# Feed-forward tail of the layer: second z transpose moved into the first MLP half, with the ScalarE and VectorE hand-offs rearranged to match

A Trainium2 kernel in raw Bass, reviewed for correctness before it was run.

## The reference

~~~python
import numpy as np
import jax
import jax.numpy as jnp
def _softmax(x, axis=-1):
    return jax.nn.softmax(x, axis=axis)
def _gelu(x):
    return jax.nn.gelu(x, approximate=True)
def _silu(x):
    return jax.nn.silu(x)
def _sigmoid(x):
    return jax.nn.sigmoid(x)
def _layernorm(x, axis=-1, eps=1e-5):
    m = jnp.mean(x, axis=axis, keepdims=True)
    v = jnp.var(x, axis=axis, keepdims=True)
    return (x - m) / jnp.sqrt(v + eps)
def _scatter_add(tgt, idx, src, axis=0):
    return tgt.at[idx].add(src)
def _segment_sum(src, seg, n):
    return jax.ops.segment_sum(src, seg, n)
kernel_name = 'mk_metaformer_d1_conv_nhwc384_1a5eb8'
def setup_inputs(seed: int = 0):
    np.random.seed(seed)
    _w = jnp.asarray
    def _rec_inputs():
        import jax
        import jax.numpy as jnp
        _gk = jax.random.key(seed)
        x = -0.0005963 + 1.001 * jax.random.normal(jax.random.fold_in(_gk, 1), (8, 32, 32, 384), jnp.float32)
        return x
    x = _rec_inputs()
    def _L0_conv_setup():
        import jax, jax.numpy as jnp
        import numpy as np
        B, H, W, DIM = (8, 32, 32, 384)
        HEAD_DIM = 32
        NUM_HEADS = DIM // HEAD_DIM
        ATTN_DIM = NUM_HEADS * HEAD_DIM
        GP_NUM = 20
        key = jax.random.key(seed)
        k1, k2, k3, k4 = jax.random.split(key, 4)
        x = jax.random.normal(k1, (B, H, W, DIM), dtype=jnp.float32)
        W_qkv = jax.random.normal(k2, (DIM, 3 * ATTN_DIM), dtype=jnp.float32) * DIM ** (-0.5)
        gp_w = jax.random.normal(k3, (GP_NUM, DIM), dtype=jnp.float32) * DIM ** (-0.5)
        t_param = jnp.ones((1,), dtype=jnp.float32)
        W_proj = jax.random.normal(k4, (ATTN_DIM, DIM), dtype=jnp.float32) * ATTN_DIM ** (-0.5)
        return {'x': x, 'W_qkv': W_qkv, 'gp_w': gp_w, 't_param': t_param, 'W_proj': W_proj}
    _L0_conv_all = _L0_conv_setup()
    _L0_conv_in = {k: v for k, v in _L0_conv_all.items() if k in ('W_qkv', 'gp_w', 't_param', 'W_proj', )}
    del _L0_conv_all
    def _L0_ffn_setup():
        import jax, jax.numpy as jnp
        import numpy as np
        D_MODEL = 384
        D_FF = 1536
        key = jax.random.key(seed)
        k_x, k1, k2, k3, k4 = jax.random.split(key, 5)
        std = 0.02
        return {'x': jax.random.normal(k_x, (16, 2048, D_MODEL), dtype=jnp.float32), 'c_fc_1': std * jax.random.normal(k1, (1536, 32), dtype=jnp.float32), 'c_fc_2': std * jax.random.normal(k2, (1, 12), dtype=jnp.float32), 'c_proj_1': std * jax.random.normal(k3, (32, 1536), dtype=jnp.float32), 'c_proj_2': std * jax.random.normal(k4, (12, 1), dtype=jnp.float32)}
    _L0_ffn_all = _L0_ffn_setup()
    _L0_ffn_in = {k: v for k, v in _L0_ffn_all.items() if k in ('c_fc_1', 'c_fc_2', 'c_proj_1', 'c_proj_2', )}
    del _L0_ffn_all
    return {
        "x": x,
        "L0_conv_W_qkv": _L0_conv_in["W_qkv"],
        "L0_conv_gp_w": _L0_conv_in["gp_w"],
        "L0_conv_t_param": _L0_conv_in["t_param"],
        "L0_conv_W_proj": _L0_conv_in["W_proj"],
        "L0_ffn_c_fc_1": _L0_ffn_in["c_fc_1"],
        "L0_ffn_c_fc_2": _L0_ffn_in["c_fc_2"],
        "L0_ffn_c_proj_1": _L0_ffn_in["c_proj_1"],
        "L0_ffn_c_proj_2": _L0_ffn_in["c_proj_2"],
    }
def reference(x, L0_conv_W_qkv, L0_conv_gp_w, L0_conv_t_param, L0_conv_W_proj, L0_ffn_c_fc_1, L0_ffn_c_fc_2, L0_ffn_c_proj_1, L0_ffn_c_proj_2):
    import jax
    import jax.numpy as jnp
    def _L0_conv_ref(x, W_qkv, gp_w, t_param, W_proj):
        import jax, jax.numpy as jnp
        import numpy as np
        B, H, W, DIM = (8, 32, 32, 384)
        HEAD_DIM = 32
        NUM_HEADS = DIM // HEAD_DIM
        ATTN_DIM = NUM_HEADS * HEAD_DIM
        GP_NUM = 20
        b, h, w, c = x.shape
        n = h * w
        scale = HEAD_DIM ** (-0.5)
        qkv = x.reshape(b, n, c) @ W_qkv
        q, k, v = jnp.split(qkv, 3, axis=-1)
        q = q.reshape(b, n, NUM_HEADS, HEAD_DIM).transpose(0, 2, 1, 3)
        k = k.reshape(b, n, NUM_HEADS, HEAD_DIM).transpose(0, 2, 1, 3)
        v = v.reshape(b, n, NUM_HEADS, HEAD_DIM).transpose(0, 2, 1, 3)
        attn = jax.nn.softmax(jnp.einsum('bhnd,bhmd->bhnm', q, k) * scale, axis=-1)
        gp = gp_w.reshape(NUM_HEADS, GP_NUM, HEAD_DIM)
        t = jax.nn.softplus(t_param)[0]
        gw = jax.nn.softmax(jnp.einsum('bhnd,hmd->bhnm', q, gp) / t, axis=-1)
        group_weight = jnp.einsum('bhnm,bhkm->bhnk', gw, gw)
        attn = attn * group_weight
        attn = attn / (attn.sum(axis=2, keepdims=True) + 1e-08)
        out = jnp.einsum('bhnm,bhmd->bhnd', attn, v)
        out = out.transpose(0, 2, 1, 3).reshape(b, h, w, ATTN_DIM)
        return out @ W_proj
    def _L0_ffn_ref(x, c_fc_1, c_fc_2, c_proj_1, c_proj_2):
        import jax, jax.numpy as jnp
        import numpy as np
        D_MODEL = 384
        D_FF = 1536
        w_fc = jnp.kron(c_fc_1, c_fc_2)
        w_proj = jnp.kron(c_proj_1, c_proj_2)
        h = x @ w_fc.T
        h = jax.nn.gelu(h, approximate=False)
        out = h @ w_proj.T
        return out
    def _gn(v, G=32, eps=1e-5):
        B_, H_, W_, C_ = v.shape
        g = v.reshape(B_, H_, W_, G, C_ // G)
        m = jnp.mean(g, axis=(1, 2, 4), keepdims=True)
        s = jnp.var(g, axis=(1, 2, 4), keepdims=True)
        return ((g - m) / jnp.sqrt(s + eps)).reshape(v.shape)
    def _ln_c(v, eps=1e-6):
        m = jnp.mean(v, axis=-1, keepdims=True)
        s = jnp.var(v, axis=-1, keepdims=True)
        return (v - m) / jnp.sqrt(s + eps)
    def _ln_t(v, eps=1e-5):
        m = jnp.mean(v, axis=-1, keepdims=True)
        s = jnp.var(v, axis=-1, keepdims=True)
        return (v - m) / jnp.sqrt(s + eps)
    def _to_tokens(v):
        B_, H_, W_, C_ = v.shape
        return v.reshape(B_, H_ * W_, C_)
    def _from_tokens(t, like):
        return t.reshape(like.shape)
    x = x + _L0_conv_ref(_ln_c(x), L0_conv_W_qkv, L0_conv_gp_w, L0_conv_t_param, L0_conv_W_proj)
    t = _to_tokens(x)
    t = t + _L0_ffn_ref(_ln_t(t), L0_ffn_c_fc_1, L0_ffn_c_fc_2, L0_ffn_c_proj_1, L0_ffn_c_proj_2)
    x = _from_tokens(t, x)
    return x
_drawn_inputs = setup_inputs
def setup_inputs(seed=0):
    import zlib
    import numpy as np
    out = dict(_drawn_inputs(seed))
    spreads = {}
    factors = {'L0_conv_gp_w': 8.0,
     'L0_ffn_c_fc_1': 8.0,
     'L0_ffn_c_fc_2': 8.0,
     'L0_ffn_c_proj_1': 8.0,
     'L0_ffn_c_proj_2': 8.0}
    for name, (base, spread) in spreads.items():
        noise = np.random.default_rng([zlib.crc32(name.encode()), seed]).standard_normal(out[name].shape)
        drawn = base * np.exp(spread * noise) if base else spread * noise
        out[name] = jnp.asarray(drawn.astype(out[name].dtype))
    for name, factor in factors.items():
        out[name] = (out[name] * factor).astype(out[name].dtype)
    return out
~~~

## The kernel before

This version passed the check below.

Parts that the change does not touch are left out, as marked.

~~~python
from contextlib import ExitStack
import concourse.bass as bass
from concourse import mybir
F32 = mybir.dt.float32
F32R = mybir.dt.float32r
ALU = mybir.AluOpType
ACT = mybir.ActivationFunctionType
X = mybir.AxisListType.X
P = 128
BATCH, TOK, DIM = 8, 1024, 384
HEAD_DIM, GP_NUM, FF = 32, 20, 1536
HEADS = DIM // HEAD_DIM
HG = P // HEAD_DIM
GROUPS = HEADS // HG
KC = DIM // P
TT = TOK // P
CH = 512
NC = TOK // CH
RING = 12
PIECES = 4
PW = TOK // PIECES
KRON = 32
KIN = DIM // KRON
FB = FF // P
NT = HG * TT
SCALE = float(HEAD_DIM) ** -0.5
SPLIT = 3 * HEAD_DIM
AUG = SPLIT + 2
def metaformer_layer(nc, x, w_qkv, w_proj, gp_blocks, t_param, fc1, fc2, p1, p2, out):
    x_t = x.rearrange("b (t p) c -> b t p c", p=P)
    out_t = out.rearrange("b (t p) c -> b t p c", p=P)
    with ExitStack() as ctx:
        def sb(name, shape, dt=F32):
            return ctx.enter_context(nc.sbuf_tensor(name, shape, dt))
        def sem(name):
            return ctx.enter_context(nc.semaphore(name))
        wqkv = sb("wqkv", [P, KC, 3 * DIM])
        wproj = sb("wproj", [P, KC, DIM])
        gpb = sb("gpb", [P, GROUPS, HG * GP_NUM])
        fc1_s = sb("fc1_s", [P, FF], F32R)
        fc2_row = sb("fc2_row", [P, DIM])
        p1_s = sb("p1_s", [P, FB, KRON])
        p2_s = sb("p2_s", [P, DIM])
        ident = sb("ident", [P, P])
        tpar = sb("tpar", [P, 8])
        x_in = sb("x_in", [P, 4, DIM])
        xn_t = sb("xn_t", [P, KC, TOK])
        attn_t = sb("attn_t", [P, GROUPS, TOK])
        z = sb("z", [P, 4, KRON])
# ... lines 50 to 92 left out
        ps = ctx.enter_context(nc.psum_tensor("ps", [P, 8, CH], F32))
# ... lines 94 to 110 left out
        pj_mm, y_ok, y_stat, y_var_ok, y_rstd_ok, z_ok = sem("pj_mm"), sem("y_ok"), sem("y_stat"), sem("y_var_ok"), sem("y_rstd_ok"), sem("z_ok")
        z_tp, zh_ok, zl_ok = sem("z_tp"), sem("zh_ok"), sem("zl_ok")
        h_mm, h_ok, p_mm, p_ev, e_mm, out_ok = sem("h_mm"), sem("h_ok"), sem("p_mm"), sem("p_ev"), sem("e_mm"), sem("out_ok")
        stored = [sem("stored0"), sem("stored1")]
        dve_step, pool_step = sem("dve_step"), sem("pool_step")
# ... lines 116 to 131 left out
        FIRST = [(0, "x", t, 1) for t in range(TT)] + [(0, w, i, 1) for w in ("q", "logit", "k") for i in range(2)]
        PER_BATCH = [len(side_work(g, True)) for g in range(GROUPS)]
        BEFORE = [sum(PER_BATCH[:g]) for g in range(GROUPS)]
# ... lines 135 to 162 left out
        def _(sp):
# ... lines 164 to 168 left out
            for dst, src_ in ((wproj[:, :, :], w_proj), (fc1_raw[:, :], fc1), (fc2_row[:, :], fc2),
                              (p1_s[:, :, :], p1), (p2_s[:, :], p2)):
                sp.dma_start(dst, src_).then_inc(weights_in, 16)
            for c in range(NC):
                sp.sem_inc(stored[c], 1)
            def halves(dram, b, c):
# ... lines 175 to 192 left out
            def restack_qk(u, h):
                if h == 0:
                    sp.wait_ge(k_split, u + 1)
                    stand_alone(sp, "sp")
                sp.wait_ge(st_mm, u * NT * NC - NC * (HG - 1 - h) + 1)
                stand_alone(sp, "sp")
                stack_qk(h)
# ... lines 200 to 241 left out
            def post(b, more):
# ... lines 243 to 245 left out
                if more:
                    for h in range(HG):
                        restack_qk(b * GROUPS + GROUPS, h)
                for c in range(NC):
                    sp.wait_ge(out_ok, b * TT + 4 * c + 5)
                    stand_alone(sp, "sp")
                    sp.dma_start(halves(out_t, b, c), (y, x_in)[c][:, :, :]).then_inc(stored[c], 16)
            run(sp, lambda *a: None, scores, lambda *a: None, post)
            for c in range(NC):
                sp.wait_ge(stored[c], 16 * BATCH + 1)
        @block.gpsimd
        def _(pool):
# ... lines 258 to 322 left out
                    if g == GROUPS - 2 and more and 1 <= m <= 4:
                        x_inverse_std(b + 1, m - 1)
            def post(b, more):
                for c in range(NC):
                    n = b * NC + c
                    pool.wait_ge(y_stat, 4 * n + 4)
                    pool.tensor_tensor(y_var[:, :], y_stats_s[:, :, 7], eps2[:, :], ALU.add).then_inc(y_var_ok, 1)
                    pool.wait_ge(y_var_ok, n + 1)
                    pool.tensor_tensor(y_rstd[:, :], y_var[:, :], minus_half[:, :], ALU.pow).then_inc(y_rstd_ok, 1)
            run(pool, lambda *a: None, scores, products, post)
        @block.scalar
        def _(act):
            act.wait_ge(t_dve, 1)
            act.activation(tpar[:, 2:3], tpar[:, 1:2], ACT.Exp).then_inc(t_exp, 1)
            act.wait_ge(t_exp, 1)
            act.activation(tpar[:, 3:4], tpar[:, 2:3], ACT.Ln, bias=1.0).then_inc(t_act, 1)
            act.sem_inc(av_ev, 1)
            act.preload_act_table_set("natural_log_exp_and_others")
            def side(b, g, more, n, what, part, u):
                bank = side_bank(b, g, n)
                psb = ps[:, 6 + bank, :]
                half = slice(part * CH, (part + 1) * CH)
                if what == "logit":
                    if part == 1:
                        for w in range(2):
                            wait_side(act, side_free, b, g, more, "logit", w)
                        if b is None:
                            act.wait_ge(t_dve, 4)
                        act.activation(gw[:, :, 0:GP_NUM], gw[:, :, 0:GP_NUM], ACT.Exp,
                                       scale=tpar[:, 6:7]).then_inc(g_exp, 1)
                    return
                if what == "lse":
                    return
                act.wait_ge(side_mm[bank], side_count(b, g, n) + 1)
                if what == "x":
                    act.copy(xn_t[:, :, part * P:(part + 1) * P],
                             psb[:, 0:DIM].rearrange("p (k n) -> p k n", k=KC)).then_inc(side_free[bank], 1)
                elif what == "q":
                    if part == 0 and b is not None:
                        act.wait_ge(g_split, u)
                    act.mul(src[:, half], psb, SCALE).then_inc(side_free[bank], 1)
                elif what == "k":
                    act.copy(k_src[:, half], psb).then_inc(side_free[bank], 1)
                elif what == "v":
                    act.copy(v_s[:, half], psb).then_inc(side_free[bank], 1)
                elif what == "g":
                    if part == 0:
                        act.wait_ge(q_split, u)
                    act.copy(src[:, half], psb).then_inc(side_free[bank], 1)
            def take_output(b, g):
                act.wait_ge(av_mm, (b * GROUPS + g + 1) * TT * PIECES)
                act.copy(attn_t[:, g, :], wide(3)).then_inc(av_ev, 1)
            def scores(b, g, more):
                u = b * GROUPS + g
                for i in range(NT):
                    act.wait_ge(s_max, u * NT + i + 1)
                    act.activation(wide(i % 3), wide(i % 3), ACT.Exp, bias=neg_max[:, i:i + 1],
                                   accum_out=row_sum[:, i:i + 1]).then_inc(s_exp, 1)
                    if i == 0 and g > 0:
                        take_output(b, g - 1)
                    if i % TT == TT - 1:
                        h = i // TT
                        act.wait_ge(s_exp, u * NT + i + 1)
                        act.activation(log_sum[:, TT * h:TT * (h + 1)], row_sum[:, TT * h:TT * (h + 1)],
                                       ACT.Ln).then_inc(s_log, 1)
                    between(lambda what: 1 if what == "logit" else -1, i, side, b, g, more, u)
            def products(b, g, more):
                u = b * GROUPS + g
                for i in range(NT):
                    for c in range(NC):
                        act.wait_ge(st_mm, (u * NT + i) * NC + c + 2)
                        if i >= RING and (i - RING) % HG == 0 and c == 0:
                            act.wait_ge(av_mm, (u * TT + (i - RING) // HG + 1) * PIECES)
                        if i == 8 and c == 0 and g == 0:
                            act.wait_ge(stored[0], 16 * b + 1)
                        if i == RING - 2 and c == 0 and (more or g < GROUPS - 1):
                            act.wait_ge(k_split, u + 2)
                        act.activation(attn[:, i % RING, c * CH:(c + 1) * CH], ps[:, c, :],
                                       ACT.Exp).then_inc(st_exp, 1)
            def post(b, more):
                take_output(b, GROUPS - 1)
                act.preload_act_table(ACT.Gelu)
                for c in range(NC):
                    bc = b * NC + c
                    act.wait_ge(z_tp, bc + 1)
                    act.copy(z_s[0:KRON, :], ps[0:KRON, 0, :]).then_inc(zh_ok, 1)
                    act.copy(z_s[2 * KRON:3 * KRON, :], ps[0:KRON, 0, :]).then_inc(zh_ok, 1)
                    for f in range(FB):
                        act.wait_ge(h_mm, bc * FB + f + 1)
                        if f >= 2 * HG:
                            act.wait_ge(p_mm, bc * KC + f // 4 - 1)
                        act.activation(attn[:, f % (2 * HG), 0:CH], ps[:, f % 3, :], ACT.Gelu).then_inc(h_ok, 1)
                    act.wait_ge(p_mm, (bc + 1) * KC)
                    act.copy(mlp_part[:, :], ps[:, 3, :]).then_inc(p_ev, 1)
                act.preload_act_table_set("natural_log_exp_and_others")
            run(act, side, scores, products, post)
        @block.tensor
        def _(pe):
            pe.wait_ge(ident_ok, 1)
            pe.wait_ge(const_ok, 2)
            pe.wait_ge(qkv_in, 16 * 2)
            pe.sem_inc(st_mm, 1)
            pe.sem_inc(gg_mm, 1)
            def side(b, g, more, n, what, part, u, step, steps):
                bank = side_bank(b, g, n)
                psb = ps[:, 6 + bank, :]
                if step == 0 and not (b is None and n < 2):
                    pe.wait_ge(side_free[bank], side_count(b, g, n))
                gn = 0 if b is None else (g + 1) % GROUPS
                if what == "x":
                    pe.wait_ge(xn_ok, (part + 1) if b is None else (b + 1) * TT + part + 1)
                    tile = (x_in, x_late)[part // 4][:, part % 4, :]
                    for k in range(KC):
                        mm = pe.transpose(psb[:, k * P:(k + 1) * P], tile[:, k * P:(k + 1) * P], ident[:, :])
                elif what in ("q", "k"):
                    if what == "q" and part == 0 and gn == 0 and step == 0:
                        for t in (TT - 2, TT - 1):
                            wait_side(pe, side_free, b, g, more, "x", t)
                    col = (what == "k") * DIM + gn * P
                    for k in range(KC * step // steps, KC * (step + 1) // steps):
                        mm = pe.matmul(psb, wqkv[:, k, col:col + P], xn_t[:, k, part * CH:(part + 1) * CH],
                                       start=(k == 0), stop=(k == KC - 1))
                elif what == "v":
                    for i in range(4 * step // steps, 4 * (step + 1) // steps):
                        t = 4 * part + i
                        for k in range(KC):
                            mm = pe.matmul(psb[:, i * P:(i + 1) * P], xn_t[:, k, t * P:(t + 1) * P],
                                           wqkv[:, k, 2 * DIM + g * P:2 * DIM + (g + 1) * P],
                                           start=(k == 0), stop=(k == KC - 1))
                elif what == "logit":
                    w = HG * GP_NUM
                    if part == 0:
                        for half in range(2):
                            wait_side(pe, side_free, b, g, more, "q", half)
                    for i in range(4):
                        t = 4 * part + i
                        mm = pe.matmul(psb[:, i * w:(i + 1) * w], src[:, t * P:(t + 1) * P], gpb[:, gn, :],
                                       start=True, stop=True)
                elif what == "g":
                    if part == 0:
                        pe.wait_ge(g_ok, u)
                    for i in range(4):
                        t = 4 * part + i
                        mm = pe.transpose(psb[:, i * P:(i + 1) * P],
                                          gw[:, HG * t:HG * (t + 1), :].rearrange("p h m -> p (h m)"), ident[:, :])
                elif what == "lse":
                    pe.wait_ge(lse_ok, (u - 1) * HG + part + 1)
                    mm = pe.transpose(psb[0:TT, 0:P], neg_lse[:, TT * part:TT * (part + 1)], ident[:, :])
                if step == steps - 1:
                    mm.then_inc(side_mm[bank], 1)
            def side_steps(b, g, more, i, u):
                for n, (at, what, part, length) in enumerate(side_work(g, more)):
                    if at <= i < at + length:
                        side(b, g, more, n, what, part, u + 1, i - at, length)
            def weigh_values(b, g, more, m, p):
                if m == 0 and p == 0:
                    for n in (len(side_work(g, more)) - 2, len(side_work(g, more)) - 1):
                        pe.wait_ge(side_free[side_bank(b, g, n)], side_count(b, g, n) + 1)
                if p == 0:
                    pe.wait_ge(vc_ok, (b * GROUPS + g) * TT + m + 2)
                for h in range(HG):
                    mm = pe.matmul(wide(3)[HEAD_DIM * h:HEAD_DIM * (h + 1), p * PW:(p + 1) * PW], vc[:, m % 2, h, :],
                                   attn[:, (HG * m + h) % RING, p * PW:(p + 1) * PW],
                                   start=(m == 0 and p % 2 == 0), stop=(m == TT - 1 and p % 2 == 1))
                mm.then_inc(av_mm, 1)
            def scores(b, g, more):
                u = b * GROUPS + g
                for i in range(NT):
                    h, t = i // TT, i % TT
                    if t == 0:
                        pe.wait_ge(stacked[h], (u + 1) * 6 * 16)
                    if i >= 3:
                        pe.wait_ge(s_exp, u * NT + i - 2)
                    elif g > 0 and i == 0:
                        pe.wait_ge(st_exp, u * NT * NC)
                    elif g > 0:
                        pe.wait_ge(a_ok, u * NT + i - 2)
                    for c in range(NC):
                        mm = pe.matmul(ps[:, 2 * (i % 3) + c, :], q_st[0:SPLIT, h, t * P:(t + 1) * P],
                                       k_st[0:SPLIT, h, c * CH:(c + 1) * CH], start=True, stop=True)
                    mm.then_inc(s_mm, 1)
                    if i == 1:
                        if g > 0:
                            for p in range(PIECES):
                                weigh_values(b, g - 1, True, TT - 1, p)
                        else:
                            pe.wait_ge(out_ok, b * TT + 1)
                    if i == 2:
                        pe.wait_ge(av_ev, u + 1)
                    side_steps(b, g, more, i, u)
                side_steps(b, g, more, NT, u)
            def products(b, g, more):
                u = b * GROUPS + g
                pe.wait_ge(s_exp, (u + 1) * NT)
                pe.wait_ge(g_stacked, (u + 1) * 6 * HG * 16)
                def transposed(n):
                    i, c = n // NC, n % NC
                    m, h = i // HG, i % HG
                    if m == 0 and c == 0:
                        pe.wait_ge(lse_in[h], (u + 1) * 32)
                    if i >= 1:
                        pe.wait_ge(st_exp, u * NT * NC + n - 1)
                    pe.matmul(ps[:, c, :], k_st[:, h, m * P:(m + 1) * P], q_st[:, h, c * CH:(c + 1) * CH],
                              start=True, stop=True).then_inc(st_mm, 1)
                def group_weights(i):
                    m, h = i // HG, i % HG
                    if i >= 2:
                        pe.wait_ge(a_ok, u * NT + i - 1)
                    for c in range(NC):
                        mm = pe.matmul(ps[:, 2 + NC * (i % 2) + c, :], ga_st[:, h, m * P:(m + 1) * P],
                                       gb_st[:, h, c * CH:(c + 1) * CH], start=True, stop=True)
                    mm.then_inc(gg_mm, 1)
                transposed(0)
                transposed(1)
                ahead = 2
                for i in range(NT):
                    group_weights(i)
                    target = NC * min(i + (2 if i < 2 else 3 if i < 4 else 4), NT)
                    n = i - HG - 2
                    behind = n >= 0 and n % PIECES == 0
                    while ahead < target - (0 if behind else 1):
                        transposed(ahead)
                        ahead += 1
                    if n >= 0:
                        weigh_values(b, g, more, n // PIECES, n % PIECES)
                    while ahead < target:
                        transposed(ahead)
                        ahead += 1
                for n in range(NT - HG - 2, NT - HG):
                    weigh_values(b, g, more, n // PIECES, n % PIECES)
            def post(b, more):
                def project(c):
                    for i in range(4):
                        t = 4 * c + i
                        for k in range(KC):
                            mm = pe.matmul(ps[:, 4 * c + i, 0:DIM], attn_t[:, k, t * P:(t + 1) * P], wproj[:, k, :],
                                           start=(k == 0), stop=(k == KC - 1))
                        mm.then_inc(pj_mm, 1)
                def transpose_z(c):
                    pe.wait_ge(z_ok, b * NC + c + 1)
                    for i in range(4):
                        mm = pe.transpose(ps[0:KRON, 0, i * P:(i + 1) * P], z[:, i, :], ident[:, :])
                    mm.then_inc(z_tp, 1)
                def mlp(c):
                    bc = b * NC + c
                    pe.wait_ge(zh_ok, 2 * (bc + 1))
                    pe.wait_ge(zl_ok, 2 * (bc + 1))
                    def mlp_out(r):
                        pe.wait_ge(h_ok, bc * FB + 4 * r + 4)
                        for j in range(4):
                            f = 4 * r + j
                            mm = pe.matmul(ps[KRON * j:KRON * (j + 1), 3, :], p1_s[:, f, :],
                                           attn[:, f % (2 * HG), 0:CH], start=(r == 0), stop=(r == FB // 4 - 1))
                        mm.then_inc(p_mm, 1)
                    for f in range(FB):
                        if f >= 3:
                            pe.wait_ge(h_ok, bc * FB + f - 2)
                        pe.matmul(ps[:, f % 3, :], fc1_s[:, f * P:(f + 1) * P], z_s[:, :],
                                  start=True, stop=True).then_inc(h_mm, 1)
                        if f % 4 == 2 and f > 4:
                            mlp_out(f // 4 - 1)
                    mlp_out(FB // 4 - 1)
                def spread(c):
                    pe.wait_ge(p_ev, b * NC + c + 1)
                    for i in range(4):
                        pe.matmul(ps[:, 4 + i, 0:DIM], mlp_part[:, i * P:(i + 1) * P], p2_s[:, :],
                                  start=True, stop=True).then_inc(e_mm, 1)
                for p in range(PIECES):
                    weigh_values(b, GROUPS - 1, more, TT - 1, p)
                pe.wait_ge(av_ev, (b + 1) * GROUPS + 1)
                project(0)
                project(1)
                transpose_z(0)
                mlp(0)
                transpose_z(1)
                pe.wait_ge(y_ok, b * TT + 8)
                spread(0)
                mlp(1)
                pe.wait_ge(out_ok, b * TT + 5)
                spread(1)
            for n, (_, what, part, _) in enumerate(FIRST):
                side(None, 0, True, n, what, part, 0, 0, 1)
            pe.wait_ge(weights_in, 16 * 5)
            pe.wait_ge(fc1_ok, 2)
            run(pe, lambda *a: None, scores, products, post)
        @block.vector
        def _(dve):
            dve.memset(k_st[SPLIT:AUG, :, :].bitcast(F32), 1.0).then_inc(const_ok, 1)
            dve.sem_inc(out_ok, 1)
            dve.wait_ge(t_in, 16)
            dve.tensor_scalar(tpar[:, 7:8], tpar[:, 0:1], -1.0, None, ALU.mult).then_inc(t_neg, 1)
            dve.wait_ge(t_neg, 1)
            dve.tensor_tensor(tpar[:, 1:2], tpar[:, 0:1], tpar[:, 7:8], ALU.min).then_inc(t_dve, 1)
            dve.wait_ge(t_act, 1)
            dve.scalar_tensor_tensor(tpar[:, 4:5], tpar[:, 0:1], 0.0, tpar[:, 3:4], ALU.max, ALU.add).then_inc(t_dve, 1)
            dve.wait_ge(t_dve, 2)
            dve.tensor_scalar(tpar[:, 5:6], tpar[:, 4:5], SCALE, None, ALU.mult).then_inc(t_dve, 1)
            dve.wait_ge(t_dve, 3)
            dve.reciprocal(tpar[:, 6:7], tpar[:, 5:6]).then_inc(t_dve, 1)
            steps = {"first": TT + 3, "batch": TT + GROUPS * 3 + NC * 9, "base": 0, "n": 0}
            def mark(ins):
                steps["n"] += 1
                ins.then_inc(dve_step, 1)
            def settle():
                dve.wait_ge(dve_step, steps["base"] + steps["n"])
            def step(ins):
                mark(ins)
                settle()
            def x_tile(t):
                return (x_in, x_late)[t // 4][:, t % 4, :]
            def x_stats(b, t):
                if t % 4 == 0:
                    dve.wait_ge(x_loaded[t // 4], 16 * (b + 1))
                step(dve.bn_stats(x_stats_s[:, t, 0:6], x_tile(t)))
                stand_alone(dve, "dve")
                dve.bn_aggr(x_stats_s[:, t, 6:8], x_stats_s[:, t, 0:6]).then_inc(x_stat, 1)
            def norm_x(b, t):
                dve.wait_ge(x_rstd_ok, b * TT + t + 1)
                dve.tensor_scalar(x_tile(t), x_tile(t), x_stats_s[:, t, 6:7], x_rstd[:, t:t + 1],
                                  ALU.subtract, ALU.mult).then_inc(xn_ok, 1)
            def side(b, g, more, n, what, part, u):
                bank = side_bank(b, g, n)
                psb = ps[:, 6 + bank, :]
                if what == "x":
                    if b is None:
                        x_stats(0, part)
                        norm_x(0, part)
                elif what == "logit":
                    dve.wait_ge(side_mm[bank], side_count(b, g, n) + 1)
                    w = NT // 2
                    logits = psb[:, 0:w * GP_NUM].rearrange("p (a m) -> p a m", m=GP_NUM)
                    step(dve.tensor_reduce(gmax[:, w * part:w * (part + 1)], logits, X, ALU.max))
                    dve.tensor_tensor(gw[:, w * part:w * (part + 1), 0:GP_NUM], logits,
                                      gmax[:, w * part:w * (part + 1)].unsqueeze(2).broadcast_to([P, w, GP_NUM]),
                                      ALU.subtract).then_inc(side_free[bank], 1)
                elif what == "k" and part == 0:
                    dve.wait_ge(g_exp, u + 1)
                    step(dve.tensor_reduce(gsum[:, :], gw[:, :, 0:GP_NUM], X, ALU.add))
                    dve.reciprocal(grec[:, :], gsum[:, :]).then_inc(g_rec, 1)
                elif what == "lse":
                    dve.wait_ge(side_mm[bank], side_count(b, g, n) + 1)
                    if part > 0:
                        dve.wait_ge(lse_in[part - 1], u * 32)
                    dve.tensor_copy(lse_hi[:, :], psb[0:TT, 0:P]).then_inc(lse_hi_ok, 1)
                    dve.wait_ge(lse_hi_ok, (u - 1) * HG + part + 1)
                    dve.tensor_tensor(lse_lo[:, :], psb[0:TT, 0:P], lse_hi[:, :].bitcast(F32),
                                      ALU.subtract).then_inc(side_free[bank], 1)
            def scores(b, g, more):
                u = b * GROUPS + g
                def lse(h):
                    cols = slice(TT * h, TT * (h + 1))
                    dve.wait_ge(s_log, u * HG + h + 1)
                    dve.tensor_tensor(neg_lse[:, cols], neg_max[:, cols], log_sum[:, cols],
                                      ALU.subtract).then_inc(lse_ok, 1)
                for i in range(NT):
                    dve.wait_ge(s_mm, u * NT + i + 1)
                    dve.tensor_reduce(neg_max[:, i:i + 1], wide(i % 3), X, ALU.max, negate=True).then_inc(s_max, 1)
                    if i % TT == 2 and i > TT:
                        lse(i // TT - 1)
                    if g == GROUPS - 1 and more:
                        if 6 <= i <= 9:
                            x_stats(b + 1, i - 2)
                        if 8 <= i <= 11:
                            norm_x(b + 1, i - 4)
                    between(lambda what: 2 if what == "k" else 0, i, side, b, g, more, u)
                lse(HG - 1)
                between(lambda what: 0, NT, side, b, g, more, u)
            def products(b, g, more):
                u = b * GROUPS + g
                def inverse_sums(m):
                    dve.wait_ge(a_ok, u * NT + HG * (m + 1))
                    if m >= 2:
                        dve.wait_ge(vc_ok, u * TT + m)
                    dve.reciprocal(crec[:, m % 2, :], csum[:, m % 2, :]).then_inc(c_ok, 1)
                for i in range(NT):
                    m, h = i // HG, i % HG
                    dve.wait_ge(st_exp, (u * NT + i + 1) * NC)
                    dve.wait_ge(gg_mm, u * NT + i + 2)
                    a = attn[:, i % RING, :]
                    dve.tensor_tensor_reduce(a, wide(1 + i % 2), a, 1.0, 1e-8, ALU.mult, ALU.add,
                                             csum[:, m % 2, h:h + 1]).then_inc(a_ok, 1)
                    if m > 0 and h == 0:
                        inverse_sums(m - 1)
                    if g == GROUPS - 2 and more and h == 2:
                        if 1 <= m <= 4:
                            x_stats(b + 1, m - 1)
                        if 2 <= m <= 5:
                            norm_x(b + 1, m - 2)
                inverse_sums(TT - 1)
            def post(b, more):
                def residual(c):
                    bc = b * NC + c
                    yt = (y, x_in)[c]
                    dve.wait_ge(y_in[c], 16 * (b + 1))
                    for i in range(4):
                        dve.wait_ge(pj_mm, bc * 4 + i + 1)
                        dve.tensor_tensor(yt[:, i, :], ps[:, 4 * c + i, 0:DIM], yt[:, i, :], ALU.add).then_inc(y_ok, 1)
                    for i in range(4):
                        dve.wait_ge(y_ok, bc * 4 + i + 1)
                        mark(dve.bn_stats(y_stats_s[:, i, 0:6], yt[:, i, :]))
                    settle()
                    stand_alone(dve, "dve")
                    for i in range(4):
                        dve.bn_aggr(y_stats_s[:, i, 6:8], y_stats_s[:, i, 0:6]).then_inc(y_stat, 1)
                    dve.wait_ge(y_stat, bc * 4 + 4)
                    for i in range(4):
                        mark(dve.scalar_tensor_tensor(yn[:, i, :], yt[:, i, :], y_stats_s[:, i, 6:7], fc2_row[:, :],
                                                      ALU.subtract, ALU.mult))
                    settle()
                    step(dve.tensor_reduce(z[:, :, :], yn[:, :, :].rearrange("p i (j l) -> p i j l", l=KIN),
                                           X, ALU.add))
                    dve.wait_ge(y_rstd_ok, bc + 1)
                    dve.tensor_tensor(z[:, :, :], z[:, :, :], y_rstd[:, :].unsqueeze(2).broadcast_to([P, 4, KRON]),
                                      ALU.mult).then_inc(z_ok, 1)
                def split_z(c):
                    bc = b * NC + c
                    dve.wait_ge(zh_ok, 2 * (bc + 1))
                    for r in (1, 3):
                        dve.tensor_tensor(z_s[KRON * r:KRON * (r + 1), :], ps[0:KRON, 0, :],
                                          z_s[0:KRON, :].bitcast(F32), ALU.subtract).then_inc(zl_ok, 1)
                def output(c):
                    yt = (y, x_in)[c]
                    for i in range(4):
                        dve.wait_ge(e_mm, b * TT + 4 * c + i + 1)
                        dve.tensor_tensor(yt[:, i, :], ps[:, 4 + i, 0:DIM], yt[:, i, :], ALU.add).then_inc(out_ok, 1)
                residual(0)
                split_z(0)
                residual(1)
                split_z(1)
                output(0)
                output(1)
            for n, (_, what, part, _) in enumerate(FIRST):
                side(None, 0, True, n, what, part, 0)
            assert steps["n"] == steps["first"], steps
            def batch(b, more):
                steps["base"], steps["n"] = steps["first"] + b * steps["batch"], 0
                for g in range(GROUPS):
                    scores(b, g, more)
                    products(b, g, more)
                post(b, more)
            with dve.Fori(0, BATCH - 1) as b:
                batch(b, True)
                assert steps["n"] == steps["batch"], steps
            batch(BATCH - 1, False)
def kernel(x, L0_conv_W_qkv, L0_conv_gp_w, L0_conv_t_param, L0_conv_W_proj,
           L0_ffn_c_fc_1, L0_ffn_c_fc_2, L0_ffn_c_proj_1, L0_ffn_c_proj_2):
    import numpy as np
    import concourse.bacc as bacc
    from concourse.bass_utils import run_bass_kernel_spmd
    def rows(w):
        w = np.asarray(w)
        return np.ascontiguousarray(w.reshape(-1, P, w.shape[1]).transpose(1, 0, 2))
    gp = np.asarray(L0_conv_gp_w).reshape(GROUPS, HG, GP_NUM, HEAD_DIM)
    blocks = np.zeros((HG, HEAD_DIM, GROUPS, HG, GP_NUM), gp.dtype)
    for j in range(HG):
        blocks[j, :, :, j, :] = gp[:, j].transpose(2, 0, 1)
    spread = np.zeros((4, KRON, KRON, KIN), np.asarray(L0_ffn_c_proj_2).dtype)
    for j in range(KRON):
        spread[:, j, j, :] = np.asarray(L0_ffn_c_proj_2)[:, 0]
    arrays = {
        "x": np.ascontiguousarray(np.asarray(x).reshape(BATCH, TOK, DIM)),
        "w_qkv": rows(L0_conv_W_qkv),
        "w_proj": rows(L0_conv_W_proj),
        "gp_blocks": blocks.reshape(P, GROUPS, HG * GP_NUM),
        "t_param": np.ascontiguousarray(np.broadcast_to(np.asarray(L0_conv_t_param).reshape(1, 1), (P, 1))),
        "fc1": np.ascontiguousarray(np.tile(np.asarray(L0_ffn_c_fc_1).T, (4, 1))),
        "fc2": np.ascontiguousarray(np.broadcast_to(np.tile(np.asarray(L0_ffn_c_fc_2)[0], KRON), (P, DIM))),
        "p1": np.ascontiguousarray(np.asarray(L0_ffn_c_proj_1).reshape(KRON, FB, P).transpose(2, 1, 0)),
        "p2": spread.reshape(P, DIM),
    }
    nc = bacc.Bacc("TRN2", target_bir_lowering=False, num_devices=1)
    args = [nc.dram_tensor(name, a.shape, mybir.dt.from_np(a.dtype), kind="ExternalInput").ap()
            for name, a in arrays.items()]
    args.append(nc.dram_tensor("out", (BATCH, TOK, DIM), F32, kind="ExternalOutput").ap())
    metaformer_layer(nc, *args)
    r = run_bass_kernel_spmd(nc, [arrays], core_ids=[0])
    return r.results[0]["out"].reshape(np.asarray(x).shape)
~~~

## The change

The change shortens the tail of each batch by overlapping the start of the second token half with the end of the first. TensorE transposes z for half 1 as soon as bank 0 has its last Gelu read, before the final `mlp_out` of half 0. ScalarE takes that z before it evacuates the MLP result of half 0. VectorE starts the low-part split as soon as the high part in `z_s[0:KRON]` exists, without waiting for its duplicate in the third quadrant.

~~~diff
--- before.py
+++ after.py
@@ -401,20 +401,28 @@
                                        ACT.Exp).then_inc(st_exp, 1)
             def post(b, more):
                 take_output(b, GROUPS - 1)
                 act.preload_act_table(ACT.Gelu)
-                for c in range(NC):
-                    bc = b * NC + c
-                    act.wait_ge(z_tp, bc + 1)
+                def take_z(c):
+                    act.wait_ge(z_tp, b * NC + c + 1)
                     act.copy(z_s[0:KRON, :], ps[0:KRON, 0, :]).then_inc(zh_ok, 1)
                     act.copy(z_s[2 * KRON:3 * KRON, :], ps[0:KRON, 0, :]).then_inc(zh_ok, 1)
+                def hidden(c):
+                    bc = b * NC + c
                     for f in range(FB):
                         act.wait_ge(h_mm, bc * FB + f + 1)
                         if f >= 2 * HG:
                             act.wait_ge(p_mm, bc * KC + f // 4 - 1)
                         act.activation(attn[:, f % (2 * HG), 0:CH], ps[:, f % 3, :], ACT.Gelu).then_inc(h_ok, 1)
-                    act.wait_ge(p_mm, (bc + 1) * KC)
+                def take_mlp(c):
+                    act.wait_ge(p_mm, (b * NC + c + 1) * KC)
                     act.copy(mlp_part[:, :], ps[:, 3, :]).then_inc(p_ev, 1)
+                take_z(0)
+                hidden(0)
+                take_z(1)
+                take_mlp(0)
+                hidden(1)
+                take_mlp(1)
                 act.preload_act_table_set("natural_log_exp_and_others")
             run(act, side, scores, products, post)
         @block.tensor
         def _(pe):
@@ -580,8 +588,11 @@
                         pe.matmul(ps[:, f % 3, :], fc1_s[:, f * P:(f + 1) * P], z_s[:, :],
                                   start=True, stop=True).then_inc(h_mm, 1)
                         if f % 4 == 2 and f > 4:
                             mlp_out(f // 4 - 1)
+                    if c == 0:
+                        pe.wait_ge(h_ok, bc * FB + FB - 2)
+                        transpose_z(1)
                     mlp_out(FB // 4 - 1)
                 def spread(c):
                     pe.wait_ge(p_ev, b * NC + c + 1)
                     for i in range(4):
@@ -593,9 +604,8 @@
                 project(0)
                 project(1)
                 transpose_z(0)
                 mlp(0)
-                transpose_z(1)
                 pe.wait_ge(y_ok, b * TT + 8)
                 spread(0)
                 mlp(1)
                 pe.wait_ge(out_ok, b * TT + 5)
@@ -735,9 +745,9 @@
                     dve.tensor_tensor(z[:, :, :], z[:, :, :], y_rstd[:, :].unsqueeze(2).broadcast_to([P, 4, KRON]),
                                       ALU.mult).then_inc(z_ok, 1)
                 def split_z(c):
                     bc = b * NC + c
-                    dve.wait_ge(zh_ok, 2 * (bc + 1))
+                    dve.wait_ge(zh_ok, 2 * bc + 1)
                     for r in (1, 3):
                         dve.tensor_tensor(z_s[KRON * r:KRON * (r + 1), :], ps[0:KRON, 0, :],
                                           z_s[0:KRON, :].bitcast(F32), ALU.subtract).then_inc(zl_ok, 1)
                 def output(c):
~~~

## The check

The check is the build for the chip, then a run in the instruction-level simulator with its race detector on. The run must end, and the outputs must be finite and agree with the reference within bounds. The ways it can end:

A. it passes
B. a data race: two accesses to the same memory (SBUF, PSUM or DRAM) that nothing orders, a PSUM bank conflict among them
C. a semaphore race: a wait that different increments can meet, or an increment or clear that is not ordered with a wait and can change what the wait sees
D. deadlock or hang: instructions wait on each other for ever, whether the build finds the cycle, the simulator stops, or the run times out
E. NaN or inf turns up in an output or on the way
F. wrong values: finite, but they differ from the reference by more than the check allows
G. a read of memory that was never written or still holds another tile's data, or an access out of bounds
H. the build refuses the kernel: no space, an operand or instruction that the hardware rules do not allow, or a check of the builder such as low-precision accumulation
I. the chip stops the program with an error

## The review, before the run

**Hoisted transpose and bank 0.** Hidden blocks use `ps[:, f % 3, :]`, so bank 0 holds f = 0, 3, 6 and 9. The new wait `h_ok >= bc * FB + FB - 2` is ten Gelus, so the read of f = 9 is finished. Blocks 10 and 11 sit in banks 1 and 2. The open accumulation of `mlp_out` is in bank 3, so the transpose does not disturb its written-bits. Safe.

**Deadlock.**
- PE now waits for `z_ok` of half 1 before `mlp_out(2)`. DVE reaches that `z_ok` through `residual(0)`, `split_z(0)` and `residual(1)`. These need `project(1)`, the y load, Pool's `y_rstd` and ScalarE's first z copy. None of them needs `mlp_out(2)`.
- ACT finishes `hidden(0)` because all twelve `h_mm` increments precede the transpose. Its `p_mm` wait for f = 8..11 is `bc * KC + 1`, met by `mlp_out(0)`, issued after f = 6.
- ACT then takes z(1), and `take_mlp(0)` gets its third `p_mm` from `mlp_out(2)`. `spread(0)` then gets `p_ev`. No cycle.

**z_s reuse.** `take_z(1)` overwrites rows that the fc1 matmuls of half 0 read. It waits for `z_tp`, which follows all twelve matmuls on PE. `split_z(0)` is covered because `mlp(0)` waited for both `zl_ok`. Safe.

**z reuse.** `residual(1)` rewrites z after the first `zh_ok`, which itself follows `z_tp`. Safe.

**attn ring.** `hidden(1)` reuses slots 0..3, which `mlp_out(2)` of half 0 reads. `take_mlp(0)` still waits for `p_mm >= (b * NC + c + 1) * KC` before it. Safe.

**mlp_part and bank 3.** `spread(0)` waits for `p_ev` and precedes `mlp(1)` on PE. `take_mlp(1)` follows the last `p_mm` of `mlp(1)`. Safe.

**Banks 4 to 7.** The `y_ok >= b * TT + 8` and `out_ok >= b * TT + 5` waits are kept. Safe.

**Counts.** Each batch still gives 4 `zh_ok`, 4 `zl_ok`, 2 `z_tp`, 24 `h_ok`, 6 `p_mm` and 2 `p_ev`. `zh_ok` is raised by ACT alone and in order, so `2 * bc + 1` can only mean the copy into `z_s[0:KRON]`. The value that the split needs is therefore present. Numerics are unchanged.

**Least trusted: `dve.wait_ge(zh_ok, 2 * bc + 1)` in `split_z`.**
- ACT issues two copies, both from `ps[0:KRON, 0, :]`. The second goes to `z_s[2 * KRON:3 * KRON, :]`.
- The old wait, `2 * (bc + 1)`, held DVE until both copies had left bank 0. The new wait releases DVE after the first.
- DVE then runs `tensor_tensor(..., ps[0:KRON, 0, :], z_s[0:KRON, :]...)` while ACT's second copy still streams 512 columns from the same bank and the same partitions 0–31.
- No semaphore orders these two reads. They will overlap: ACT starts the second copy at once, and it lasts several hundred nanoseconds.
- The SBUF side is clean: ACT writes partitions 64–95 while DVE writes 32–63 and 96–127.
- Both PSUM accesses are reads, so no byte goes stale by the usual definition of a race. The Trainium skill's page "PSUM — Partial Sum Buffer" says, however, that ScalarE and VectorE on one bank and quadrant at once collide, read against read included, and that the readers mostly get wrong data.
- The visible code elsewhere hands each bank from one engine to the next by semaphore. The hazard occurs in both halves of every batch, first at batch 0, c = 0.
- The remaining doubt is whether the detector counts two reads as a bank conflict. If it does not, nothing else here fails.

Chances: A 34%, B 58%, C 2%, D 2%, E 0.5%, F 1.5%, G 0.5%, H 0.5%, I 1%.

Forecast: B

## The result

The version failed with a data race.

~~~text
PsumBankConflict: PSUM bank conflict (core 0): DVE READ(ps) and the earlier Activation READ(ps) both use PSUM bank 0, partitions 0-31, and nothing orders them: the earlier instruction is Activation instruction #355 and engine DVE is only synchronized with Activation instructions through #354. Two engines may not access one 2048-byte PSUM bank within the same 32-partition quadrant at the same time, reads included and whether or not their bytes overlap (here partitions 0-31 on Activation and 0-31 on DVE): the bank is one single-ported RAM per partition and the hardware does not arbitrate. On trn2 the NEFF runs to completion and NRT reports TRAINIUM_NC_ERROR_TYPE_PSUM_COLLISION (NRT_EXEC_COMPLETED_WITH_ERR, code 1004), a colliding read can return corrupted data and a colliding Activation or DVE write is mostly dropped; measured for every pairing of a PE write, an Activation read or write and a DVE read or write in one block, clean across quadrants and across banks. Order the two with a semaphore wait, or put them on different banks. (neuron-cc's scheduler fences such pairs, in a pass concourse does not run; Tile serializes the accesses to each PSUM bank.)
Prior Instruction I-2936 : ACT TensorCopy out=[dt.float32r@z_s_set+32768:[[512, 32], [1, 512]]] in=[dt.float32@ps_set:[[4096, 32], [1, 512]]]  update:S[zh_ok]++1
Current Instruction I-9652 : DVE TensorTensor wait:S[zh_ok]>=R[DVE_tmp_9649] out=[dt.float32r@z_s_set+16384:[[512, 32], [1, 512]]] in=[dt.float32@ps_set:[[4096, 32], [1, 512]], dt.float32@z_s_set:[[512, 32], [1, 512]]] op=AluOpType.subtract  update:S[zl_ok]++1
~~~

## The repair

A later version passed the same check. Against the failing version:

~~~diff
--- before.py
+++ after.py
@@ -740,19 +740,19 @@
                                                       ALU.subtract, ALU.mult))
                     settle()
                     step(dve.tensor_reduce(z[:, :, :], yn[:, :, :].rearrange("p i (j l) -> p i j l", l=KIN),
                                            X, ALU.add))
                     dve.wait_ge(y_rstd_ok, bc + 1)
                     dve.tensor_tensor(z[:, :, :], z[:, :, :], y_rstd[:, :].unsqueeze(2).broadcast_to([P, 4, KRON]),
                                       ALU.mult).then_inc(z_ok, 1)
                 def split_z(c):
                     bc = b * NC + c
-                    dve.wait_ge(zh_ok, 2 * bc + 1)
+                    dve.wait_ge(zh_ok, 2 * (bc + 1))
                     for r in (1, 3):
                         dve.tensor_tensor(z_s[KRON * r:KRON * (r + 1), :], ps[0:KRON, 0, :],
                                           z_s[0:KRON, :].bitcast(F32), ALU.subtract).then_inc(zl_ok, 1)
                 def output(c):
                     yt = (y, x_in)[c]
                     for i in range(4):
                         dve.wait_ge(e_mm, b * TT + 4 * c + i + 1)
                         dve.tensor_tensor(yt[:, i, :], ps[:, 4 + i, 0:DIM], yt[:, i, :], ALU.add).then_inc(out_ok, 1)
                 residual(0)
~~~

## Why

The fault is the lowered threshold in `split_z`: `dve.wait_ge(zh_ok, 2 * bc + 1)` where `dve.wait_ge(zh_ok, 2 * (bc + 1))` stood before.

For each half, ScalarE raises `zh_ok` twice, once per copy, and both copies read `ps[0:KRON, 0, :]`. The first writes `z_s[0:KRON, :]` and the second writes `z_s[2 * KRON:3 * KRON, :]`. Before half `bc` the count is `2 * bc`, so the first copy brings it to `2 * bc + 1` and the second to `2 * bc + 2`.

The old wait needed both increments. The new one needs only the first, which is enough for the data: the split reads the high part from `z_s[0:KRON, :]`, and the first copy has written it.

The split also reads `ps[0:KRON, 0, :]` itself. With the new wait, nothing puts that VectorE read after ScalarE's second read of the same bank and the same partitions 0–31. The later waits on `zl_ok` order PE behind the split; they do not order the split behind the second copy.

The tool names exactly this pair:
- The prior instruction is an ACT copy with output `z_s_set+32768`. With a row of 512 elements, 32768 / 512 = 64, which is `2 * KRON`: the second copy.
- The current instruction is a DVE subtract with output `z_s_set+16384`. 16384 / 512 = 32, which is `KRON * r` for r = 1: the first subtract of the loop.
- Both read `ps_set` from its start over 32 partitions and 512 columns: bank 0, partitions 0–31.
- DVE "is only synchronized with Activation instructions through #354", one short of #355, the second copy. That is the missing increment.

The SBUF outputs lie on different partitions, and both PSUM accesses are reads. The complaint is about the shared bank and quadrant; no stale byte is involved.

The repair changes one line, back to `dve.wait_ge(zh_ok, 2 * (bc + 1))`. Both ACT copies have then completed before the split reads bank 0. This is a cure: it creates the missing order between the two accesses. The price is that DVE starts its split one ACT copy later.

The rest of the change is unrelated to this failure and stays in the version that passed: `take_z`, `hidden`, `take_mlp` and their new order, the `h_ok` wait with `transpose_z(1)` before the last `mlp_out`, and the removal of `transpose_z(1)` from the `post` sequence.

The message does not name the batch or half of the reported pair: the DVE threshold is held in a register, and counting up to Activation instruction #355 needs `side_work`, which is left out here. It also does not show how far the two reads overlapped in time: the message says only that nothing orders them. No timing is shown, so what the earlier start would have saved is unknown.

## On a chip

Yes, wherever the two reads overlap: the Trainium skill's page "PSUM — Partial Sum Buffer" reports ScalarE-read against VectorE-read on one bank and quadrant as measured on trn2, ending in status 1004 with mostly wrong data for the colliding readers. Wrong data here would go into parts of `z_s`, the fc1 matmul's input. No chip run of this kernel is shown; ACT issues the second copy straight after the first, so overlap is likely but not demonstrated.

## The review in hindsight

The review forecast B and named the line, the two engines, the bank and the partitions that the tool reported. The deciding step was to go past the data dependence. It first granted that `2 * bc + 1` guarantees the value in `z_s[0:KRON]`. It then asked what else the old threshold had been holding back, and found the second read of `ps[0:KRON, 0, :]`. It also cleared the SBUF partitions, which left the PSUM bank as the only conflict.

One statement went further than the evidence. "They will overlap" is a claim about timing; the message establishes only that the reads are unordered, which is all the checker needs. That the hazard first occurs at batch 0, c = 0 follows from the code, though the printed message does not name the batch or half.

The review left open whether two reads count as a bank conflict for the detector. The run settles that they do.

## What to carry to other kernels

When a wait is relaxed to a smaller count, list everything the dropped increments ordered, including PSUM accesses of the instructions that raise them, as well as the value the waiter needs. For PSUM, ask which engines can be in one bank and 32-partition quadrant at once, and count reads against reads. Where a producer reads one bank and quadrant several times in a row, check each of those reads for an order against the other engine's access; a wait meant to follow them all has to cover the last increment.
